# A change to a kernel

A Trainium2 kernel in raw Bass. Each change is traced through the code before it is run; then its result is given, and at the end why.

## The inputs

From the reference program:

~~~python
kernel_name = 'mk_flamingo_gated_d2_seqx_r4_74d05b'
~~~

The reference program's inputs, by name, type and shape:

~~~text
x: float32 [8, 256, 256]
ctx_512: float32 [8, 120, 128]
g_xattn: float32 [2]
g_ffn: float32 [2]
L0_xattn_Wq: float32 [256, 256]
L0_xattn_bq: float32 [256]
L0_xattn_Wk: float32 [128, 256]
L0_xattn_bk: float32 [256]
L0_xattn_Wv: float32 [128, 256]
L0_xattn_bv: float32 [256]
L0_ffn_gate_w: float32 [12, 256]
L0_ffn_expert_bias: float32 [12]
L0_ffn_w1: float32 [8, 512, 256]
L0_ffn_w2: float32 [8, 256, 512]
L1_xattn_Wq: float32 [256, 256]
L1_xattn_bq: float32 [256]
L1_xattn_Wk: float32 [128, 256]
L1_xattn_bk: float32 [256]
L1_xattn_Wv: float32 [128, 256]
L1_xattn_bv: float32 [256]
L1_xattn_Wo: float32 [256, 256]
L1_xattn_bo: float32 [256]
L1_ffn_weight: float32 [256, 256]
L1_ffn_bias: float32 [256]
~~~

## The kernel

This version passes the check below. Parts that the changes do not touch are left out, as marked.

~~~python
import itertools
from contextlib import ExitStack
import concourse.bass as bass
import numpy as np
from concourse import mybir
ALU = mybir.AluOpType
ACT = mybir.ActivationFunctionType
AX = mybir.AxisListType.X
F32, F32R, BF16, F16, I32 = (mybir.dt.float32, mybir.dt.float32r, mybir.dt.bfloat16, mybir.dt.float16,
                             mybir.dt.int32)
P = 128
B, S, D = 8, 256, 256
LK = 120
U = S // P
TILES = B * U
C = D // P
# ... lines 17 to 19 left out
CHUNK = 512
# ... lines 21 to 26 left out
HEADS, DK = 16, 16
NB = 4
# ... lines 29 to 36 left out
        self.eng, self.sem, self.tick, self.n, self.seen = eng, sem, tick, 0, 0
    def mark(self, ins):
        ins.then_inc(self.sem, 1)
        self.n = self.n + 1
        self.seen += 1
    def settle(self):
        self.eng.wait_ge(self.sem, self.n)
    def settle_apart(self):
        wait_apart(self.eng, self.sem, self.n, self.tick)
def wait(eng, sem, value):
    if not isinstance(value, int) or value > 0:
        eng.wait_ge(sem, value)
# ... lines 49 to 52 left out
def cols(i, n):
    return slice(i * n, i * n + n) if isinstance(i, int) else bass.ds(i * n, n)
def build(nc, x, ctxT, wq0T, wk0, wv0, bq0, bk0, bv0, gateT, gbias, wmoe, wq1, wk1, wv1, wo1,
          bq1, bk1, bv1, bo1, wfT, bf, gains, c_ident, c_tri, c_count, c_token, c_head, out):
    ctx = ExitStack()
    with ctx:
        HB = B // 2 * LK
        def sb(name, shape, dt=F32, stack=ctx):
            return stack.enter_context(nc.sbuf_tensor(name, shape, dt))
        def sem(name):
            return ctx.enter_context(nc.semaphore(name))
        two = [ctx.enter_context(nc.psum_tensor(f"two{i}", [P, 1024], F32)) for i in range(4)]
        bank = [two[i // 2][:, i % 2 * 512:i % 2 * 512 + 512] for i in range(8)]
        xn_d = nc.dram_tensor("xn_d", [1 + B * S, D], F32).ap()
        y_d = nc.dram_tensor("y_d", [Y_ROWS, D], F32).ap()
        x_sb = sb("x_sb", [P, TILES * D])
        ident = sb("ident", [P, P])
# ... lines 70 to 73 left out
        half = sb("half", [P, U])
# ... lines 75 to 94 left out
        bq1_sb = sb("bq1_sb", [P, C])
# ... lines 96 to 110 left out
        wq1_sb = sb("wq1_sb", [P, C, D])
# ... lines 112 to 122 left out
        before = sb("before", [P, E_FFN, E_FFN], F32, con)
# ... lines 124 to 198 left out
        sel = sb("sel", [P, NB, LK], F32R)
        kpart = sb("kpart", [P, 2, C * LK])
        know = sb("know", [P, 2, 2 * C, 2, LK], F32R)
# ... lines 202 to 205 left out
        var2 = sb("var2", [P, 2, U])
        less2 = sb("less2", [P, 2, U])
        rstd2 = sb("rstd2", [P, 2, U])
# ... lines 209 to 213 left out
        xq2 = sb("xq2", [P, 2, U, D])
        xT2 = sb("xT2", [P, C, S])
        qh = sb("qh", [P, 2, C, S], F32R)
        ql = sb("ql", [P, 2, C, S], F32R)
        nm = sb("nm", [P, U, HEADS])
        nmx = sb("nmx", [P, U, P])
        nmT = sb("nmT", [P, S], F32R)
        pT = sb("pT", [LK, C, 2, 4 * S])
        vT = sb("vT", [P, C, 2 * S])
        rsum2 = sb("rsum2", [P, C, HEADS])
        att_o = sb("att_o", [P, C, U, P])
        oT = sb("oT", [P, C, S])
# ... lines 226 to 262 left out
        (x2_ok, st2_ok, var2_ok, rstd2_ok, xn2_ok, xt_done, xt_ok, q_done, q_ok, ql_ok, kp_ok, know_ok, v_ok,
         sel_ok, s_done, max_ok, nmx_ok, nt_done, nmT_ok, st_done, e_ok, pv_done2, vT_ok, w_done, o_ok, ot_done, oT_ok,
         bo_ok, bv_done, wo_done, x3_ok, var3_ok, rstd3_ok, xn3_ok, amax_ok, vT_last, xc3_last, rowmax_ok,
         y_half, act_half, pe_half, dve_half, pool_half) = sems(
# ... lines 267 to 277 left out
        y_here = [sem(f"y_here{k}") for k in range(2)]
        stored = [sem(f"stored{k}") for k in range(4)]
        def ahead_of(i, k, n):
# ... lines 281 to 293 stand in the diff
            return two[1 + n % 3]
# ... lines 295 to 309 stand in the diff
        IN_CTX, IN_CON, IN_CST = 16 * 3, 16 * 4, 16 * 6
        block = ctx.enter_context(nc.Block())
        P1 = [("kt1", m, h) for m in range(C) for h in range(2)] + [("v1", b, 0) for b in range(B)]
# ... lines 313 to 320 left out
        def _(sp):
# ... lines 322 to 360 left out
            for u, sem_of in ((0, y_half), (1, y_here[0])):
# ... lines 362 to 372 left out
        def _(pool):
# ... lines 374 to 389 left out
            own = Chain(pool, pool_own, pool_tick)
            def root(b, rstd_t, var_t, less_t, out_sem):
                own.mark(pool.tensor_tensor(rstd_t[:, b, :], var_t[:, b, :], half[:], ALU.pow))
                own.settle()
                pool.tensor_tensor(less_t[:, b, :], less_t[:, b, :], rstd_t[:, b, :], ALU.mult).then_inc(out_sem, 1)
# ... lines 395 to 438 left out
            def inverse(rstd_t, var_t, less_t, out_sem):
                own.mark(pool.tensor_tensor(rstd_t, var_t, half[:], ALU.pow))
                own.settle()
                pool.tensor_tensor(less_t, less_t, rstd_t, ALU.mult).then_inc(out_sem, 1)
# ... lines 443 to 451 stand in the diff
                    inverse(rstd3[:, b % 2, :], var3[:, b % 2, :], less3[:, b % 2, :], rstd3_ok)
                else:
                    pool.tensor_tensor(rstd3[:, b % 2, :], var3[:, b % 2, :], half[:], ALU.pow).then_inc(rstd3_ok, 1)
            def split_keys(b):
                wait(pool, know_ok, b)
                own.mark(pool.tensor_copy(kpart[:, 0].bitcast(F32R), kt1[:, cols(b, C * LK)]))
                own.settle()
                pool.tensor_tensor(kpart[:, 1], kt1[:, cols(b, C * LK)], kpart[:, 0], ALU.subtract).then_inc(kp_ok, 1)
            def values_of(b):
                wait(pool, pv_done2, 4 * (b - 2))
                pool.tensor_copy(vnow[:, b % 3, :, 0:DK],
                                 v1[:, cols(b, D)].rearrange("p (h d) -> p h d", d=DK)).then_inc(v_ok, 1)
            pool.wait_ge(y_done, BLOCKS)
            split_keys(0)
# ... lines 466 to 482 stand in the diff
                act.dma_start(dst[:], src).then_inc(ctx_in, 16)
            for dst, src in ((wq0_sb, wq0T), (bq0_sb, bq0)):
                act.dma_start(dst[:], src).then_inc(wq_in, 16)
# ... lines 486 to 490 left out
            def copy_kt0(b):
                act.wait_ge(kt_done, b + 1)
                wait(act, kq_done, b - 1)
                for m in range(C):
                    ins = nc.scalar.activation(kt0[:, b % 2, m, :], bank[5][:, m * LK:(m + 1) * LK], ACT.Identity,
                                               bias=bk0_sb[:, m:m + 1])
                ins.then_inc(kt_ok, 1)
            def copy_xT(b):
                act.wait_ge(xT_done, b + 1)
                wait(act, scores_done, b - 1)
                nc.scalar.activation(xT[:, b % 2, :], bank[7][:], ACT.Copy).then_inc(xT_copied, 1)
# ... lines 502 to 508 left out
            def copy_probT(b):
                act.wait_ge(probT_done, b + 1)
                wait(act, pv_done, b)
                nc.scalar.activation(probT[:], bank[0][0:LK, 0:S], ACT.Copy).then_inc(probT_copied, 1)
            def norm0(b):
                act.wait_ge(rstd0_ok, b + 1)
                wait(act, xT_done, b - 1)
                for u in range(U):
                    ins = nc.scalar.activation(xq[:, b % 2, u * D:(u + 1) * D], x_sb[:, cols(2 * b + u, D)], ACT.Identity,
                                               scale=rstd0[:, b, u:u + 1], bias=less0[:, b, u:u + 1])
                ins.then_inc(xq_ready, 1)
            def norm1(b):
# ... lines 521 to 523 left out
                for u in range(U):
                    ins = nc.scalar.activation(xq1[:, b % 2, u * D:(u + 1) * D], x_sb[:, cols(2 * b + u, D)], ACT.Identity,
                                               scale=rstd1[:, b, u:u + 1], bias=less1[:, b, u:u + 1])
                ins.then_inc(xq1_ready, 1)
            def high(j):
# ... lines 529 to 532 left out
                nc.scalar.activation(wh[:, c], wl[:, c].bitcast(F32), ACT.Copy).then_inc(split_h, 1)
# ... lines 534 to 567 left out
            nc.scalar.activation(cols_are[:], count[:, 0:BLOCKS].unsqueeze(2).to_broadcast([P, BLOCKS, 2]), ACT.Copy,
                                 scale=float(P))
# ... lines 570 to 575 left out
            for n, (what, m, h) in enumerate(P1):
                act.wait_ge(p1_mm, n + 1)
                if what == "kt1":
                    half_of = kt1[:].rearrange("p (b c k) -> p b c k", b=B, c=C)[:, h * B // 2:(h + 1) * B // 2, m, :]
                    nc.scalar.activation(half_of,
                                         p1_bank(n)[:, 0:HB].rearrange("p (b k) -> p b k", k=LK), ACT.Identity,
                                         bias=bk1_sb[:, m:m + 1]).then_inc(p1_act, 1)
                else:
                    nc.scalar.activation(v1[:, m * D:(m + 1) * D], p1_bank(n)[0:LK, 0:D], ACT.Copy).then_inc(p1_act, 1)
            act.wait_ge(dif_ok, 1)
            nc.scalar.activation(ex[:], dif[:], ACT.Exp).then_inc(ex_ok, 1)
            def xh_of(i, k):
                wait(act, xgT_done, 2 * i + k + 1)
                wait(act, h_done, 2 * i + k - 1)
                nc.scalar.activation(xh[:, k, :], bank[k][:, 0:D], ACT.Copy).then_inc(xh_ok, 1)
            def th_of(i, k):
                wait(act, h_done, 2 * i + k + 1)
                wait(act, gate_ok, 2 * i + k)
                nc.scalar.activation(th[:], bank[2 + k][:], ACT.Tanh, scale=0.5).then_inc(th_ok, 1)
            def gh_of(i, k):
                wait(act, g_done, 2 * i + k + 1)
                wait(act, y_done, 2 * i + k - 1)
                nc.scalar.activation(gh[:, k, :], bank[4 + k][:], ACT.Copy).then_inc(gh_ok, 1)
            def keep_y(i, k):
                wait(act, y_done, 2 * i + k + 1)
                wait(act, y_stored[k], 16 * i)
                nc.scalar.activation(y_sb[:, k, :], bank[6 + k][:, 0:D], ACT.Copy).then_inc(y_kept, 1)
# ... lines 603 to 620 left out
            def norm2(b):
                act.wait_ge(rstd2_ok, b + 1)
                wait(act, xt_done, b - 1)
                for u in range(U):
                    ins = nc.scalar.activation(xq2[:, b % 2, u, :], x_sb[:, cols(2 * b + u, D)], ACT.Identity,
                                               scale=rstd2[:, b % 2, u:u + 1], bias=less2[:, b % 2, u:u + 1])
                ins.then_inc(xn2_ok, 1)
            def copy_xT2(b):
# ... lines 629 to 643 stand in the diff
                                     ACT.Copy).then_inc(out_sem, 1)
            def copy_q_half(u, n, q_sem, out_sem):
                act.wait_ge(q_sem, n)
                for m in range(C):
                    ins = nc.scalar.activation(qh[:, 0, m, rows(u)], bank[u][:, m * S + u * P:m * S + u * P + P], ACT.Identity,
                                               bias=bq1_sb[:, m:m + 1])
                ins.then_inc(out_sem, 1)
            def mask_keys(b):
                act.wait_ge(kp_ok, b + 1)
                wait(act, st_done, 2 * (b - 1))
                for k in range(2):
                    ins = nc.scalar.activation(know[:, b % 2, :, k, :], kpart[:].rearrange("p s (c k) -> p (s c) k", c=C),
                                               ACT.Copy, scale=kmask[:, k:k + 1])
                ins.then_inc(know_ok, 1)
            def copy_q(b):
# ... lines 659 to 675 stand in the diff
                nc.scalar.activation(vT[:, r, :], valued(b, r), ACT.Copy).then_inc(vT_ok, 1)
# ... lines 677 to 687 stand in the diff
                    t = cols(2 * b + u, D)
                    ins = nc.scalar.activation(xn_sb[:, t], x_sb[:, t], ACT.Identity, scale=rstd3[:, b % 2, u:u + 1],
                                               bias=less3[:, b % 2, u:u + 1])
                ins.then_inc(xn3_ok, 1)
            def centre_last():
                act.wait_ge(var3_ok, B)
                for u in range(U):
                    nc.scalar.activation(xn_sb[:, cols(2 * (B - 1) + u, D)], x_sb[:, cols(2 * (B - 1) + u, D)], ACT.Identity,
                                         bias=less3[:, (B - 1) % 2, u:u + 1]).then_inc(xc3_last, 1)
            def scale_last():
# ... lines 698 to 700 left out
                for u in range(U):
                    t = cols(2 * (B - 1) + u, D)
                    ins = nc.scalar.activation(xn_sb[:, t], xn_sb[:, t], ACT.Copy, scale=rstd3[:, (B - 1) % 2, u:u + 1])
                ins.then_inc(xn3_ok, 1)
# ... lines 705 to 746 stand in the diff
                if b == B - 1:
                    act.wait_ge(xn3_ok, B)
                wait(act, yt_ok, b - 2)
                nc.scalar.activation(yq[:, b % 3, :], xn_sb[:, cols(b, U * D)], ACT.Copy,
                                     scale=red[:, 6:7]).then_inc(yq_ok, 1)
            def copy_y8T(b):
                act.wait_ge(y8_done, b + 1)
                wait(act, acc_done, b - 1)
                nc.scalar.activation(y8T[:, b % 2, :], bank[2 + b % 2][:].bitcast(BF16)[:, 0:C * S],
                                     ACT.Copy).then_inc(y8T_ok, 1)
            def rescale(b):
                act.wait_ge(acc_done, b + 1)
                wait(act, of_ok, b - 1)
                nc.scalar.activation(zf[:, b % 2, :], bank[4 + b % 4][:], ACT.Copy, scale=red[:, 13:14]).then_inc(zf_ok, 1)
            def scaled_up(b):
# ... lines 762 to 764 left out
                nc.scalar.activation(ym[:, b % 2, :], xn_sb[:, cols(b, U * D)], ACT.Copy,
                                     scale=red[:, 12:13]).then_inc(ym_ok, 1)
# ... lines 767 to 800 left out
        def _(dve):
            own = Chain(dve, dve_own, dve_tick)
# ... lines 803 to 1037 left out
            def combine(b, u):
                t = cols(2 * b + u, D)
                if (b, u) == (0, 0):
                    dve.wait_ge(y_half, 16)
                else:
                    dve.wait_ge(y_here[b % 2], 16 * (b // 2 + 1))
                for k in range(2):
                    ins = dve.scalar_tensor_tensor(x_sb[:, t], yg[:, b % 2, k, u, :],
                                                   cw[:, cols((2 * b + u) + k * TILES, 1)], x_sb[:, t], ALU.mult, ALU.add)
                    if k == 0:
                        then(ins)
                ins.then_inc(x2_ok, 1)
            def stats2(b, u):
                dve.wait_ge(x2_ok, 2 * b + u + 1)
                dve.bn_stats(stat2[:, u, :], x_sb[:, cols(2 * b + u, D)]).then_inc(st2_ok, 1)
            def spread(stat_t, mean_t, var_t, less_t, out_sem):
# ... lines 1054 to 1057 left out
                dve.tensor_scalar(var_t, mean_t[:, :, 1], EPS, None, ALU.add).then_inc(out_sem, 1)
            def spread2(b):
                dve.wait_ge(st2_ok, 2 * b + 2)
                wait(dve, xn2_ok, b - 1)
                spread(stat2, mean2[:, b % 2], var2[:, b % 2, :], less2[:, b % 2, :], var2_ok)
            def spread_half(u, out_sem):
# ... lines 1064 to 1066 left out
                dve.tensor_scalar(var2[:, 0, u:u + 1], mean2[:, 0, u, 1:2], EPS, None, ALU.add).then_inc(out_sem, 1)
            def low_q_half(u, n, q_sem, out_sem):
                dve.wait_ge(q_sem, n)
                for m in range(C):
                    ins = dve.scalar_tensor_tensor(ql[:, 0, m, rows(u)], bank[u][:, m * S + u * P:m * S + u * P + P],
                                                   bq1_sb[:, m:m + 1], qh[:, 0, m, rows(u)], ALU.add, ALU.subtract)
                ins.then_inc(out_sem, 1)
# ... lines 1074 to 1080 stand in the diff
                dve.wait_ge(s_done, 2 * b + u + 1)
                src = ring(ring_of_scores(b, u) + p)[:].rearrange("p (j n) -> p j n", j=2)[:, :, 0:HG * LK]
                dve.tensor_reduce(nm[:, u, 2 * HG * p:2 * HG * (p + 1)].rearrange("p (j h) -> p j h", j=2),
                                  src.rearrange("p j (h k) -> p j h k", k=LK), AX, ALU.max, negate=True).then_inc(max_ok, 1)
            def split_max(b):
                dve.wait_ge(max_ok, 4 * b + 4)
                wait(dve, nt_done, b)
                at = nmx[:].rearrange("p u (j i) -> p (u j) i", i=2 * DK)
                src = nm[:].rearrange("p u (j i) -> p (u j) i", i=HG)
                then(dve.tensor_copy(at[:, :, 0:2 * HG:2].bitcast(F32R), src))
                dve.tensor_tensor(at[:, :, 1:2 * HG:2], src, at[:, :, 0:2 * HG:2], ALU.subtract).then_inc(nmx_ok, 1)
# ... lines 1092 to 1098 stand in the diff
            def add_attention(b):
                t = cols(b, U * D)
                dve.wait_ge(wo_done, b + 1)
                dve.wait_ge(xn2_ok, b + 1)
                dve.scalar_tensor_tensor(x_sb[:, t], projected(b), gain[:, 2:3], x_sb[:, t], ALU.mult,
                                         ALU.add).then_inc(x3_ok, 1)
            def spread3(b):
                dve.wait_ge(x3_ok, b + 1)
                wait(dve, xn3_ok, b - 1)
                for u in range(U):
                    ins = dve.bn_stats(stat3[:, u, :], x_sb[:, cols(2 * b + u, D)])
                then(ins)
                spread(stat3, mean3[:, b % 2], var3[:, b % 2, :], less3[:, b % 2, :], var3_ok)
            def largest_of(b):
                dve.wait_ge(xn3_ok, b + 1)
                dve.tensor_reduce(amx[:, b:b + 1], xn_sb[:, cols(b, U * D)], AX, ALU.max,
                                  apply_absolute_value=True).then_inc(amax_ok, 1)
# ... lines 1116 to 1135 left out
            dve.tensor_copy(sel[:], wide(own_head[:], LK)).then_inc(sel_ok, 1)
            def copy_last_values():
                dve.wait_ge(pv_done2, 4 * (B - 1) + 2)
                dve.wait_ge(w_done, 2 * (B - 2) + 1)
                dve.tensor_copy(vT[:, 0, :], valued(B - 1, 0)).then_inc(vT_last, 1)
# ... lines 1141 to 1149 left out
            def split_bf():
                dve.wait_ge(bf_in, 16)
                then(dve.tensor_scalar(bfp[:], bf_sb[:], red[0:3, 7:8], None, ALU.mult))
                then(dve.tensor_copy(bfh[:], bfp[:]))
                dve.scalar_tensor_tensor(bfn[:], bfh[:].bitcast(F32), ident[0:3, 1:2], bfp[:], ALU.mult, ALU.subtract)
            combine(0, 0)
            stats2(0, 0)
            spread_half(0, dve_half)
            combine(0, 1)
            stats2(0, 1)
# ... lines 1160 to 1166 stand in the diff
            low_q_half(1, 1, q_ok, ql_ok)
            maxima(0, 0, 0)
            maxima(0, 0, 1)
# ... lines 1170 to 1214 stand in the diff
            dve.wait_ge(red_done, 2)
            then(dve.tensor_reduce(red[:, 2:3], bank[0][:, 0:P], AX, ALU.max))
            then(dve.reciprocal(red[:, 4:5], red[:, 2:3]))
# ... lines 1218 to 1280 left out
        def _(pe):
# ... lines 1282 to 1493 left out
            with pe.Fori(1, PAIRS - 3) as i:
                pair(i)
            for i in range(PAIRS - 3, PAIRS):
# ... lines 1497 to 1503 stand in the diff
                                           xq2[:, b % 2, u, c * P:(c + 1) * P], ident[:])
                ins.then_inc(xt_done, 1)
            def transpose_half(u, n, xn_sem, out_sem):
                pe.wait_ge(xn_sem, n)
                for c in range(C):
                    ins = pe.transpose(bank[u][:, c * S + u * P:c * S + u * P + P], xq2[:, 0, u, c * P:(c + 1) * P], ident[:])
                ins.then_inc(out_sem, 1)
            def queries_half(u, n, xT_sem, out_sem):
                pe.wait_ge(xT_sem, n)
                for m in range(C):
                    for c in range(C):
# ... lines 1515 to 1537 stand in the diff
                else:
                    pe.wait_ge(ql_ok, b + 1)
                pe.wait_ge(know_ok, b + 1)
                n = ring_of_scores(b, u)
                ring_free(pe, n)
                ring_free(pe, n + 1)
                for c in range(C):
                    for i, (q, part) in enumerate(((qh, 0), (qh, 1), (ql, 0))):
                        for j in range(NB):
                            g = slice(32 * j, 32 * j + 32)
                            at = j % 2 * 512 + c * 2 * LK
                            ins = pe.matmul(ring(n + j // 2)[:, at:at + 2 * LK], q[g, b % 2, c, u * P:(u + 1) * P],
# ... lines 1550 to 1582 stand in the diff
                    wait(pe, x3_ok, b)
                for j in range(NB):
                    ins = pe.matmul(valued(b, r)[32 * j:32 * j + 32, p * S:(p + 1) * S],
                                    vnow[:, b % 3, 8 * r + 4 * p + j, :], pT[:, r, p, j * S:(j + 1) * S], start=True,
                                    stop=True, skip_group_check=True)
                ins.then_inc(pv_done2, 1)
            def transpose_values(b, r):
                if b < B - 1:
                    pe.wait_ge(vT_ok, 2 * b + r + 1)
                elif r == 0:
# ... lines 1593 to 1613 stand in the diff
                          skip_group_check=True)
            def project_half(b, u, c, last):
                ins = pe.matmul(projected(b)[:, u * D:(u + 1) * D], oT[:, c, u * P:(u + 1) * P], wo1_sb[:, c, :],
# ... lines 1617 to 1701 stand in the diff
                pe.wait_ge(y8_ok, b + 1)
                wait(pe, y8T_ok, b - 1)
                dst = bank[2 + b % 2][:].bitcast(BF16)
# ... lines 1705 to 1779 left out
~~~

## The check

Each version is built for the chip and then run in the instruction-level simulator with its race detector on. The run must end, and the outputs must be finite and agree with the reference within bounds. A version can fail by a data race, a semaphore race, a deadlock, NaN or inf, wrong values, a read of memory that it has not written, or a refusal by the build. The simulator fills memory that was never written with NaN and refuses most reads of bytes that still belong to an earlier tile. The race detector takes semaphore waits and drains, with what follows from them, as order. Queue order serves between TensorE's matmuls and transposes, except in the row-tile case below; on another engine it does not order a compute instruction's write after an earlier compute instruction's read, whatever the distance. It also counts as data races, when nothing orders them, two engines on one PSUM bank and 32-partition quadrant, reads included; two matmuls from different row tiles of one tiling mode into one bank and quadrant; and two Pool instructions in which different Q7 cores both read or both write the same 16 partitions, the cores being counted from each operand's start partition. A wait on an engine's compute instruction covers its earlier compute instructions. Most reads of SBUF or PSUM bytes last written under another tensor's name are refused, padding included.

## Change 1, to the kernel above

~~~diff
--- before.py
+++ after.py
@@ -281,13 +281,15 @@
             return i + (k + n) // 2, (k + n) % 2
         def live(i, k, n):
             return not isinstance(i, int) or 0 <= 2 * i + k + n < BLOCKS
-        RING_OF_PROJECT = 8 * (B - 1) + 4
-        def keys_of(b, r, p):
-            return two[0] if (b, r, p) == (B - 1, 1, 1) else ring(ring_of_keys(b, r) + p)
         def valued(b, r):
-            return bank[4 + r] if b == B - 1 else bank[r]
+            return bank[4 + r] if b == B - 1 else bank[1 - r]
+        def turned(b, r):
+            return {B - 1: bank[4 + r], B - 2: bank[1 - r]}.get(b, bank[1])
+        def outputs(b):
+            return {B - 1: bank[6], B - 2: bank[1]}.get(b, bank[0])
         def projected(b):
-            return {B - 2: ring(RING_OF_PROJECT)[:, 0:CHUNK], B - 1: bank[7]}.get(b, bank[1])
+            return {B - 1: bank[7], B - 2: bank[1]}.get(b, bank[0])
+        BOTH, FIRST, SECOND = slice(0, 2), slice(0, 1), slice(1, 2)
         def rows(u):
             return slice(u * P, u * P + P)
         def ring(n):
@@ -295,15 +297,11 @@
         def ring_of_scores(b, u):
             return 8 * b + 2 * u
         def ring_of_keys(b, r):
-            return 8 * b + 4 + 2 * r + (b == B - 1)
+            return 8 * b + 4 + 2 * r
         def ring_free(eng, n):
             if n >= 3:
                 b, q = (n - 3) // 8, (n - 3) % 8
-                if n - 3 == RING_OF_PROJECT:
-                    eng.wait_ge(x3_ok, B - 1)
-                elif n - 3 > RING_OF_PROJECT:
-                    eng.wait_ge(e_ok, 4 * b + q - 4)
-                elif q < 4:
+                if q < 4:
                     eng.wait_ge(max_ok, 4 * b + q + 1)
                 else:
                     eng.wait_ge(e_ok, 4 * b + q - 3)
@@ -443,9 +441,6 @@
             def root2(b):
                 pool.wait_ge(var2_ok, b + 1)
                 inverse(rstd2[:, b % 2, :], var2[:, b % 2, :], less2[:, b % 2, :], rstd2_ok)
-            def root_half(u, var_sem, out_sem):
-                pool.wait_ge(var_sem, 1)
-                pool.tensor_tensor(rstd2[:, 0, u:u + 1], var2[:, 0, u:u + 1], half[:, 0:1], ALU.pow).then_inc(out_sem, 1)
             def root3(b):
                 pool.wait_ge(var3_ok, b + 1)
                 if b < B - 1:
@@ -466,17 +461,19 @@
             pool.memset(vnow[:, :, :, DK + 1:2 * DK], 0.0)
             pool.memset(vnow[:, :, :, DK:DK + 1], 1.0)
             values_of(0)
-            root_half(0, dve_half, pool_half)
-            root_half(1, var2_ok, rstd2_ok)
-            for t in range(2, B + 4):
-                if 0 < t - 1 < B:
-                    values_of(t - 1)
-                if 0 <= t - 1 < B:
-                    root2(t - 1)
+            pool.wait_ge(dve_half, 1)
+            pool.tensor_tensor(rstd2[:, 0, 0:1], var2[:, 0, 0:1], half[:, 0:1], ALU.pow).then_inc(pool_half, 1)
+            pool.wait_ge(var2_ok, 1)
+            own.mark(pool.tensor_tensor(rstd2[:, 0, 1:2], var2[:, 0, 1:2], half[:, 0:1], ALU.pow))
+            own.settle()
+            pool.tensor_tensor(less2[:, 0, 1:2], less2[:, 0, 1:2], rstd2[:, 0, 1:2], ALU.mult).then_inc(rstd2_ok, 1)
+            for t in range(1, B + 4):
                 if 0 <= t - 4:
                     root3(t - 4)
-                if 0 < t - 1 < B:
-                    split_keys(t - 1)
+                if t < B:
+                    split_keys(t)
+                    root2(t)
+                    values_of(t)
         @block.scalar
         def _(act):
             for dst, src in ((wk0_sb, wk0), (bk0_sb, bk0)):
@@ -629,15 +626,17 @@
                 act.wait_ge(xt_done, b + 1)
                 wait(act, q_done, b)
                 nc.scalar.activation(xT2[:].rearrange("p c s -> p (c s)"), bank[0][:], ACT.Copy).then_inc(xt_ok, 1)
-            def centre_half(u, var_sem):
-                act.wait_ge(var_sem, 1)
-                nc.scalar.activation(xq2[:, 0, u, :], x_sb[:, cols(u, D)], ACT.Identity,
-                                     bias=less2[:, 0, u:u + 1]).then_inc(act_half, 1)
-            def norm_half(u, rstd_sem, out_sem):
-                act.wait_ge(rstd_sem, 1)
-                act.wait_ge(act_half, 1 + 3 * u)
-                nc.scalar.activation(xq2[:, 0, u, :], xq2[:, 0, u, :], ACT.Copy,
-                                     scale=rstd2[:, 0, u:u + 1]).then_inc(out_sem, 1)
+            def norm_first_half():
+                act.wait_ge(dve_half, 1)
+                nc.scalar.activation(xq2[:, 0, 0, :], x_sb[:, cols(0, D)], ACT.Identity,
+                                     bias=less2[:, 0, 0:1]).then_inc(act_half, 1)
+                act.wait_ge(pool_half, 1)
+                act.wait_ge(act_half, 1)
+                nc.scalar.activation(xq2[:, 0, 0, :], xq2[:, 0, 0, :], ACT.Copy, scale=rstd2[:, 0, 0:1]).then_inc(act_half, 1)
+            def norm_second_half():
+                act.wait_ge(rstd2_ok, 1)
+                nc.scalar.activation(xq2[:, 0, 1, :], x_sb[:, cols(1, D)], ACT.Identity, scale=rstd2[:, 0, 1:2],
+                                     bias=less2[:, 0, 1:2]).then_inc(xn2_ok, 1)
             def copy_xT_half(u, n, xt_sem, out_sem):
                 act.wait_ge(xt_sem, n)
                 nc.scalar.activation(xT2[:, :, rows(u)], bank[u].rearrange("p (c s) -> p c s", c=C)[:, :, rows(u)],
@@ -659,17 +658,17 @@
                 act.wait_ge(q_done, b + 1)
                 wait(act, st_done, 2 * (b - 1))
                 for m in range(C):
-                    ins = nc.scalar.activation(qh[:, b % 2, m, :], bank[0][:, m * S:(m + 1) * S], ACT.Identity,
+                    ins = nc.scalar.activation(qh[:, b % 2, m, :], bank[1][:, m * S:(m + 1) * S], ACT.Identity,
                                                bias=bq1_sb[:, m:m + 1])
                 ins.then_inc(q_ok, 1)
             def copy_max(b):
                 act.wait_ge(nt_done, b + 1)
                 wait(act, st_done, 2 * b)
-                nc.scalar.activation(nmT[:], bank[1][:, 0:S], ACT.Copy).then_inc(nmT_ok, 1)
+                nc.scalar.activation(nmT[:], bank[0][:, 0:S], ACT.Copy).then_inc(nmT_ok, 1)
             def exp_of(b, r, p):
-                act.wait_ge(st_done, 2 * b + r + 1)
+                act.wait_ge(st_done, 2 * b + r + 1 + (p if (b, r) == (B - 1, 1) else 0))
                 wait(act, pv_done2, 4 * (b - 1) + 2 * r + p + 1)
-                nc.scalar.activation(pT[:, r, p, :], keys_of(b, r, p)[0:LK, :], ACT.Exp).then_inc(e_ok, 1)
+                nc.scalar.activation(pT[:, r, p, :], ring(ring_of_keys(b, r) + p)[0:LK, :], ACT.Exp).then_inc(e_ok, 1)
             def copy_values(b, r):
                 act.wait_ge(pv_done2, 4 * b + 2 * r + 2)
                 wait(act, w_done, 2 * (b - 1) + r + 1)
@@ -677,11 +676,11 @@
             def copy_oT(b):
                 act.wait_ge(ot_done, 2 * b + 2)
                 wait(act, wo_done, b)
-                nc.scalar.activation(oT[:].rearrange("p c s -> p (c s)"), bank[1][:], ACT.Copy).then_inc(oT_ok, 1)
+                nc.scalar.activation(oT[:].rearrange("p c s -> p (c s)"), outputs(b), ACT.Copy).then_inc(oT_ok, 1)
             def copy_last_oT(r):
                 act.wait_ge(ot_done, 2 * (B - 1) + r + 1)
                 act.wait_ge(wo_done, B - 1)
-                nc.scalar.activation(oT[:, r, :], bank[6][:, r * S:(r + 1) * S], ACT.Copy).then_inc(oT_ok, 1)
+                nc.scalar.activation(oT[:, r, :], outputs(B - 1)[:, r * S:(r + 1) * S], ACT.Copy).then_inc(oT_ok, 1)
             def norm3(b):
                 act.wait_ge(rstd3_ok, b + 1)
                 for u in range(U):
@@ -705,42 +704,39 @@
             act.wait_ge(l1_in, 16 * 4)
             nc.scalar.activation(one2[:], ones[0:2, :], ACT.Copy).then_inc(one2_ok, 1)
             mask_keys(0)
-            centre_half(0, dve_half)
-            norm_half(0, pool_half, act_half)
+            norm_first_half()
             copy_xT_half(0, 1, pe_half, act_half)
-            centre_half(1, var2_ok)
-            norm_half(1, rstd2_ok, xn2_ok)
+            norm_second_half()
             copy_q_half(0, 2, pe_half, act_half)
             copy_xT_half(1, 1, xt_done, xt_ok)
             copy_q_half(1, 1, q_done, q_ok)
             norm2(1)
             for t in range(2, B + 2):
-                if 0 <= t - 1 < B:
+                if 0 <= t - 3:
+                    copy_values(t - 3, 1)
+                if t - 1 < B:
                     copy_xT2(t - 1)
-                if 0 <= t - 3 < B:
+                    mask_keys(t - 1)
+                if 0 <= t - 3:
                     copy_oT(t - 3)
-                if 0 <= t - 1 < B:
-                    mask_keys(t - 1)
-                if 0 <= t - 2 < B:
-                    copy_max(t - 2)
-                if 0 <= t - 4:
-                    norm3(t - 4)
-                if 0 <= t - 1 < B:
+                if 0 <= t - 5:
+                    norm3(t - 5)
+                copy_max(t - 2)
+                exp_of(t - 2, 0, 0)
+                if t - 1 < B:
                     copy_q(t - 1)
-                if 0 <= t - 2 < B:
-                    for r in range(C):
-                        for p in range(2):
-                            exp_of(t - 2, r, p)
-                if 0 <= t - 2 < B - 1:
+                exp_of(t - 2, 0, 1)
+                exp_of(t - 2, 1, 0)
+                exp_of(t - 2, 1, 1)
+                if t - 2 < B - 1:
                     copy_values(t - 2, 0)
-                if 0 <= t - 2 < B - 1:
-                    copy_values(t - 2, 1)
                 if t < B:
                     norm2(t)
-            norm3(B - 2)
             copy_values(B - 1, 1)
+            norm3(B - 3)
             copy_last_oT(0)
             copy_last_oT(1)
+            norm3(B - 2)
             centre_last()
             scale_last()
             def scaled(b):
@@ -1074,7 +1070,7 @@
             def low_q(b):
                 dve.wait_ge(q_ok, b + 1)
                 for m in range(C):
-                    ins = dve.scalar_tensor_tensor(ql[:, b % 2, m, :], bank[0][:, m * S:(m + 1) * S], bq1_sb[:, m:m + 1],
+                    ins = dve.scalar_tensor_tensor(ql[:, b % 2, m, :], bank[1][:, m * S:(m + 1) * S], bq1_sb[:, m:m + 1],
                                                    qh[:, b % 2, m, :], ALU.add, ALU.subtract)
                 ins.then_inc(ql_ok, 1)
             def maxima(b, u, p):
@@ -1092,7 +1088,7 @@
             def divide(b, r):
                 dve.wait_ge(w_done, 2 * b + r + 1)
                 wait(dve, ot_done, 2 * (b - 1) + r + 1)
-                at = valued(b, r).rearrange("p (h d) -> p h d", d=2 * DK)
+                at = turned(b, r).rearrange("p (h d) -> p h d", d=2 * DK)
                 then(dve.reciprocal(rsum2[:, r, :], at[:, :, DK]))
                 dve.tensor_tensor(att_o[:, r].rearrange("p u (h d) -> p (u h) d", d=DK), at[:, :, 0:DK],
                                   wide(rsum2[:, r, :], DK), ALU.mult).then_inc(o_ok, 1)
@@ -1160,7 +1156,7 @@
             spread_half(1, var2_ok)
             combine(1, 0)
             combine(1, 1)
-            low_q_half(0, 5, act_half, dve_half)
+            low_q_half(0, 4, act_half, dve_half)
             stats2(1, 0)
             stats2(1, 1)
             spread2(1)
@@ -1170,45 +1166,44 @@
             maxima(0, 1, 0)
             maxima(0, 1, 1)
             split_max(0)
-            for u in range(U):
-                combine(2, u)
-                stats2(2, u)
-            for t in range(3, B + 2):
-                if 0 <= t - 1 < B:
-                    spread2(t - 1)
-                if 0 <= t - 2 < B:
-                    low_q(t - 2)
+            for t in range(2, B + 1):
                 if t < B:
                     combine(t, 0)
-                if 0 <= t - 4 < B:
-                    add_attention(t - 4)
+                    combine(t, 1)
+                    stats2(t, 0)
+                if 0 <= t - 4:
                     spread3(t - 4)
-                if 0 <= t - 2 < B:
-                    maxima(t - 2, 0, 0)
-                    maxima(t - 2, 0, 1)
-                if 0 <= t - 3 < B:
-                    divide(t - 3, 0)
-                    divide(t - 3, 1)
-                if 0 <= t - 2 < B:
-                    maxima(t - 2, 1, 0)
-                    maxima(t - 2, 1, 1)
-                    split_max(t - 2)
+                low_q(t - 1)
                 if t < B:
-                    stats2(t, 0)
-                    combine(t, 1)
                     stats2(t, 1)
                 if 0 <= t - 5:
                     largest_of(t - 5)
+                if t < B:
+                    spread2(t)
+                if 0 <= t - 3:
+                    add_attention(t - 3)
+                maxima(t - 1, 0, 0)
+                maxima(t - 1, 0, 1)
+                divide(t - 2, 0)
+                if t == B:
+                    divide(t - 2, 1)
+                maxima(t - 1, 1, 0)
+                if t < B:
+                    divide(t - 2, 1)
+                maxima(t - 1, 1, 1)
+                split_max(t - 1)
+            spread3(B - 3)
+            largest_of(B - 4)
+            split_bf()
             add_attention(B - 2)
             spread3(B - 2)
-            split_bf()
-            largest_of(B - 3)
             copy_last_values()
             divide(B - 1, 0)
             divide(B - 1, 1)
-            largest_of(B - 2)
+            largest_of(B - 3)
             add_attention(B - 1)
             spread3(B - 1)
+            largest_of(B - 2)
             largest_of_last()
             dve.wait_ge(amax_ok, B + 1)
             dve.tensor_reduce(red[:, 0:1], amx[:], AX, ALU.max, apply_absolute_value=True).then_inc(red_ok, 1)
@@ -1497,7 +1492,7 @@
                 pair(i)
             def transpose_x(b):
                 pe.wait_ge(xn2_ok, b + 1)
-                wait(pe, o_ok, 2 * (b - 2) + 1)
+                wait(pe, vT_ok, 2 * (b - 1))
                 for c in range(C):
                     for u in range(U):
                         ins = pe.transpose(bank[0][:, c * S + u * P:c * S + u * P + P],
@@ -1515,23 +1510,24 @@
                         ins = pe.matmul(bank[u][:, m * S + u * P:m * S + u * P + P], wq1_sb[:, c, m * P:(m + 1) * P],
                                         xT2[:, c, rows(u)], start=(c == 0), stop=(c == C - 1))
                 ins.then_inc(out_sem, 1)
-            def unread(n, width):
+            def unread(n, width, at=2):
                 for _ in range(n):
-                    pe.matmul(bank[2][:, 0:width], wq1_sb[:, 0, 0:P], wq1_sb[:].rearrange("p c n -> p (c n)")[:, 0:width],
+                    pe.matmul(bank[at][:, 0:width], wq1_sb[:, 0, 0:P], wq1_sb[:].rearrange("p c n -> p (c n)")[:, 0:width],
                               start=True, stop=True)
             def transpose_max(b):
                 pe.wait_ge(nmx_ok, b + 1)
-                wait(pe, oT_ok, b)
-                for u in range(U):
-                    ins = pe.transpose(bank[1][:, u * P:(u + 1) * P], nmx[:, u, :], ident[:])
+                wait(pe, oT_ok, min(b, B - 2))
+                for u in range(U):
+                    ins = pe.transpose(bank[0][:, u * P:(u + 1) * P], nmx[:, u, :], ident[:])
                 ins.then_inc(nt_done, 1)
-            def queries(b):
+            def queries(b, m):
                 pe.wait_ge(xt_ok, b + 1)
-                for m in range(C):
-                    for c in range(C):
-                        ins = pe.matmul(bank[0][:, m * S:(m + 1) * S], wq1_sb[:, c, m * P:(m + 1) * P], xT2[:, c, :],
-                                        start=(c == 0), stop=(c == C - 1))
-                ins.then_inc(q_done, 1)
+                wait(pe, o_ok, 2 * (b - 1))
+                for c in range(C):
+                    ins = pe.matmul(bank[1][:, m * S:(m + 1) * S], wq1_sb[:, c, m * P:(m + 1) * P], xT2[:, c, :],
+                                    start=(c == 0), stop=(c == C - 1))
+                if m == C - 1:
+                    ins.then_inc(q_done, 1)
             def scores(b, u):
                 if (b, u) == (0, 0):
                     pe.wait_ge(dve_half, 2)
@@ -1550,33 +1546,35 @@
                                             know[g, b % 2, part * C + c].rearrange("p k n -> p (k n)"),
                                             start=(i == 0), stop=(i == 2), skip_group_check=True)
                 ins.then_inc(s_done, 1)
-            def scores_by_key(b, r):
+            def products_by_key(b, r, k, i, tiles):
+                for j in range(2 * tiles.start, 2 * tiles.stop):
+                    g = slice(32 * j, 32 * j + 32)
+                    at = j % 2 * 512 + k * S
+                    w, a = ((know[g, b % 2, r, k, :], qh[g, b % 2, r, :]),
+                            (know[g, b % 2, C + r, k, :], qh[g, b % 2, r, :]),
+                            (know[g, b % 2, r, k, :], ql[g, b % 2, r, :]),
+                            (sel[g, 2 * r + k, :], nmT[g, :]))[i]
+                    ins = pe.matmul(ring(ring_of_keys(b, r) + j // 2)[0:LK, at:at + S], w, a, start=(i == 0 and k == 0),
+                                    stop=(i == 3), skip_group_check=True)
+                return ins
+            def scores_by_key(b, r, tiles=BOTH):
                 pe.wait_ge(ql_ok, b + 1)
                 pe.wait_ge(know_ok, b + 1)
-                n = ring_of_keys(b, r)
-                ring_free(pe, n)
-                if (b, r) != (B - 1, 1):
-                    ring_free(pe, n + 1)
-                for maxima in (False, True):
-                    if maxima:
-                        pe.wait_ge(nmT_ok, b + 1)
-                    for k in range(2):
-                        for i in (3,) if maxima else range(3):
-                            for j in range(NB):
-                                g = slice(32 * j, 32 * j + 32)
-                                at = j % 2 * 512 + k * S
-                                w, a = ((know[g, b % 2, r, k, :], qh[g, b % 2, r, :]),
-                                        (know[g, b % 2, C + r, k, :], qh[g, b % 2, r, :]),
-                                        (know[g, b % 2, r, k, :], ql[g, b % 2, r, :]),
-                                        (sel[g, 2 * r + k, :], nmT[g, :]))[i]
-                                ins = pe.matmul(keys_of(b, r, j // 2)[0:LK, at:at + S], w, a, start=(i == 0 and k == 0),
-                                                stop=(i == 3), skip_group_check=True)
+                for n in range(tiles.start, tiles.stop):
+                    ring_free(pe, ring_of_keys(b, r) + n)
+                for k in range(2):
+                    for i in range(3):
+                        products_by_key(b, r, k, i, tiles)
+            def less_maxima(b, r, tiles=BOTH):
+                pe.wait_ge(nmT_ok, b + 1)
+                for k in range(2):
+                    ins = products_by_key(b, r, k, 3, tiles)
                 ins.then_inc(st_done, 1)
             def values(b, r, p):
                 pe.wait_ge(e_ok, 4 * b + 2 * r + p + 1)
                 pe.wait_ge(v_ok, b + 1)
                 if b == B - 1:
-                    pe.wait_ge(e_ok, 4 * b + 1)
+                    pe.wait_ge(e_ok, 4 * b + 2)
                 elif r == 0:
                     pe.wait_ge(ql_ok, b + 2)
                 else:
@@ -1593,21 +1591,21 @@
                     pe.wait_ge(vT_last, 1)
                 else:
                     pe.wait_ge(vT_ok, 2 * (B - 1) + 1)
+                if r == 1 and b < B - 2:
+                    pe.wait_ge(o_ok, 2 * b + 1)
                 for u in range(U):
                     for p in range(2):
-                        ins = pe.transpose(valued(b, r)[:, (2 * u + p) * P:(2 * u + p + 1) * P],
+                        ins = pe.transpose(turned(b, r)[:, (2 * u + p) * P:(2 * u + p + 1) * P],
                                            vT[:, r, p * S + u * P:p * S + u * P + P], ident[:])
                 ins.then_inc(w_done, 1)
             def transpose_o(b, r):
-                pe.wait_ge(o_ok, 2 * b + 2)
-                for u in range(U):
-                    ins = pe.transpose(bank[1][:, r * S + u * P:r * S + u * P + P], att_o[:, r, u, :], ident[:])
-                ins.then_inc(ot_done, 1)
-            def transpose_last_o(r):
-                pe.wait_ge(o_ok, 2 * (B - 1) + r + 1)
-                pe.wait_ge(e_ok, 4 * (B - 1) + 2)
-                for u in range(U):
-                    ins = pe.transpose(bank[6][:, r * S + u * P:r * S + u * P + P], att_o[:, r, u, :], ident[:])
+                pe.wait_ge(o_ok, 2 * b + r + 1)
+                if b < B - 2:
+                    pe.wait_ge(xt_ok, b + 3)
+                elif b == B - 1:
+                    pe.wait_ge(e_ok, 4 * b + 3)
+                for u in range(U):
+                    ins = pe.transpose(outputs(b)[:, r * S + u * P:r * S + u * P + P], att_o[:, r, u, :], ident[:])
                 ins.then_inc(ot_done, 1)
             def start_projection(b):
                 pe.matmul(projected(b), one2[:], bo2[:].unsqueeze(1).to_broadcast([2, U, D]), start=True, stop=False,
@@ -1617,85 +1615,91 @@
                                 start=False, stop=last, skip_group_check=True)
                 if last:
                     ins.then_inc(wo_done, 1)
-            def project(b):
-                pe.wait_ge(oT_ok, b + 1)
-                if b < B - 2:
-                    pe.wait_ge(nmT_ok, b + 2)
-                else:
-                    ring_free(pe, RING_OF_PROJECT)
-                start_projection(b)
-                for u in range(U):
-                    for c in range(C):
-                        project_half(b, u, c, u == U - 1 and c == C - 1)
+            def project(b, u):
+                if u == 0:
+                    pe.wait_ge(oT_ok, b + 1)
+                    if b < B - 2:
+                        pe.wait_ge(nmT_ok, b + 2)
+                    start_projection(b)
+                for c in range(C):
+                    project_half(b, u, c, u == U - 1 and c == C - 1)
             pe.wait_ge(l1_in, 16 * 4)
             pe.wait_ge(y_kept, BLOCKS)
-            unread(4, C * D)
             for c in range(C):
                 ins = pe.matmul(bank[1][0:2, 0:D], bv1_sb[:, c:c + 1].to_broadcast([P, 2]), wo1_sb[:, c, :], start=c == 0,
                                 stop=c == C - 1)
             ins.then_inc(bv_done, 1)
+            unread(8, C * D)
+            pe.wait_ge(y_half, 16)
+            unread(4, C * D)
+            pe.wait_ge(dve_half, 1)
+            unread(3, C * D)
+            transpose_half(0, 2, act_half, pe_half)
+            unread(2, D)
+            queries_half(0, 3, act_half, pe_half)
+            transpose_half(1, 1, xn2_ok, xt_done)
+            unread(3, D)
+            queries_half(1, 1, xt_ok, q_done)
             pe.wait_ge(sel_ok, 1)
             pe.wait_ge(one2_ok, 1)
             pe.wait_ge(bo_ok, 1)
-            unread(3, C * D)
-            pe.wait_ge(y_half, 16)
-            unread(2, C * D)
-            pe.wait_ge(dve_half, 1)
-            unread(1, C * D)
-            transpose_half(0, 2, act_half, pe_half)
-            unread(1, D)
-            queries_half(0, 3, act_half, pe_half)
-            transpose_half(1, 1, xn2_ok, xt_done)
-            unread(1, D)
-            queries_half(1, 1, xt_ok, q_done)
-            for t in range(1, B + 1):
-                if 0 <= t - 1 < B:
-                    scores(t - 1, 0)
-                if 0 <= t - 2 < B:
+            scores(0, 0)
+            unread(4, D, 0)
+            for t in range(1, B):
+                if 0 <= t - 2:
                     values(t - 2, 1, 0)
                     values(t - 2, 1, 1)
                     transpose_values(t - 2, 0)
+                scores(t - 1, 1)
+                transpose_x(t)
+                if 0 <= t - 2:
                     transpose_values(t - 2, 1)
-                if 0 <= t - 1 < B:
-                    scores(t - 1, 1)
-                if t < B:
-                    transpose_x(t)
-                if 0 <= t - 2 < B:
                     transpose_o(t - 2, 0)
+                scores_by_key(t - 1, 0)
+                if 0 <= t - 2:
                     transpose_o(t - 2, 1)
-                if t == B:
-                    pe.wait_ge(oT_ok, B - 1)
-                    ring_free(pe, RING_OF_PROJECT)
-                    start_projection(B - 2)
-                    for c in range(C):
-                        project_half(B - 2, 0, c, False)
-                if t < B:
-                    queries(t)
-                if 0 <= t - 1 < B:
-                    transpose_max(t - 1)
-                    scores_by_key(t - 1, 0)
-                    if t == B:
-                        for c in range(C):
-                            project_half(B - 2, 1, c, c == C - 1)
-                if 0 <= t - 2 < B - 2:
-                    project(t - 2)
-                if 0 <= t - 1 < B:
-                    scores_by_key(t - 1, 1)
-                    values(t - 1, 0, 0)
-                    values(t - 1, 0, 1)
-            values(B - 1, 1, 0)
+                queries(t, 0)
+                transpose_max(t - 1)
+                queries(t, 1)
+                less_maxima(t - 1, 0)
+                if 0 <= t - 2:
+                    project(t - 2, 0)
+                scores_by_key(t - 1, 1)
+                less_maxima(t - 1, 1)
+                if 0 <= t - 2:
+                    project(t - 2, 1)
+                values(t - 1, 0, 0)
+                scores(t, 0)
+                values(t - 1, 0, 1)
+            values(B - 2, 1, 0)
+            values(B - 2, 1, 1)
+            transpose_values(B - 2, 0)
+            scores(B - 1, 1)
+            transpose_values(B - 2, 1)
+            scores_by_key(B - 1, 0)
+            transpose_o(B - 2, 0)
+            transpose_o(B - 2, 1)
+            project(B - 2, 0)
+            transpose_max(B - 1)
+            project_half(B - 2, 1, 0, False)
+            less_maxima(B - 1, 0)
+            scores_by_key(B - 1, 1, FIRST)
+            less_maxima(B - 1, 1, FIRST)
+            project_half(B - 2, 1, 1, True)
+            scores_by_key(B - 1, 1, SECOND)
+            less_maxima(B - 1, 1, SECOND)
+            for r in range(C):
+                for p in range(2):
+                    values(B - 1, r, p)
             transpose_values(B - 1, 0)
-            values(B - 1, 1, 1)
-            transpose_last_o(0)
             transpose_values(B - 1, 1)
-            pe.wait_ge(oT_ok, B)
+            transpose_o(B - 1, 0)
             start_projection(B - 1)
-            project_half(B - 1, 0, 0, False)
-            project_half(B - 1, 1, 0, False)
-            transpose_last_o(1)
-            pe.wait_ge(oT_ok, B + 1)
-            project_half(B - 1, 0, 1, False)
-            project_half(B - 1, 1, 1, True)
+            transpose_o(B - 1, 1)
+            for r in range(C):
+                pe.wait_ge(oT_ok, B + r)
+                for u in range(U):
+                    project_half(B - 1, u, r, r == C - 1 and u == U - 1)
             whole(0, 2, 0)
             pe.wait_ge(wf8_ok, 1)
             def turn(b):
~~~

### Trace

1. Hunks in order.
 - Helpers: `valued` becomes bank[1-r], `turned` and `outputs` are new, `projected` is bank 0 (bank 1 at B-2, bank 7 at B-1), and ring_of_keys(7,1) moves from 61 to 62. `ring_free` loses its projection case.
 - Pool: the root of half 1 now also forms less2*rstd2; the loop order is root3, split_keys, root2, values_of.
 - ACT: first halves are rewritten, q is read from bank 1 and max from bank 0, exp(7,1,1) waits st_done 17, `copy_last_oT` reads outputs(7), and the loop is reordered.
 - DVE: low_q reads bank 1, divide reads `turned`, low_q_half waits act_half 4, and the loop is reordered.
 - PE: transpose_x waits vT_ok; queries, scores_by_key and project are split; transpose_o absorbs transpose_last_o; loop and tail are rewritten.

2. Does the start still count right? act_half goes 1 and 2 in `norm_first_half`, 3 in copy_xT_half(0), 4 in copy_q_half(0). PE waits 2 then 3, DVE waits 4, and pe_half gives 1 and 2. All match. `less2[:, 0, 1:2]` is multiplied after `own.settle()` and read after rstd2_ok 1. `unread(4, D, 0)` overwrites bank 0 after scores(0,0), which waited dve_half 2, so both bank 0 readers are finished.

3. The bo_ok wait moved behind transpose_half(1), which writes bank 1, where the bv sums lie. Their reader is in left-out lines, so nothing is decided there. If it sits on DVE ahead of spread_half(1), var2_ok through xn2_ok orders it.

4. Middle trip, PE t=4, bank 0.
 - values(2,1,*) wait x3_ok 2, so add_attention(1) has read the projection.
 - transpose_x(4) waits vT_ok 6, after copy_values(2,1).
 - transpose_o(2,0) waits xt_ok 5.
 - transpose_max(3) waits oT_ok 3.
 - project(2,0) waits nmT_ok 4 and starts a fresh group; nothing else enters bank 0 before project(2,1).
 Every handover in bank 0 carries a wait.

5. Same trip, bank 1. transpose_values(2,0) waits vT_ok 5. transpose_values(2,1) waits vT_ok 6 and o_ok 5. queries(4,0) waits o_ok 6. values(3,0,0) waits ql_ok 5, which follows copy_q(4) through q_ok. Bank 1 is clean.

6. Can t=4 lock?
 - scores(3,1) on rings 26 and 27 needs e_ok 12 and max_ok 13; maxima(3,0,0) precedes divide(2,0) on DVE.
 - scores_by_key(3,0) needs max_ok 15; before that maximum DVE needs w_done 5, issued earlier on PE.
 - ACT runs copy_max(3), exp(3,0,0), copy_q(4); PE issues queries(4,1) and less_maxima(3,0) before anything that needs copy_q(4).
 - scores_by_key(3,1) needs e_ok 13, which is that first exp.
 No cycle appears.

7. Pool and the norm loop. split_keys(t) needs know_ok t, from mask_keys(t-1) one ACT trip earlier. values_of(t) needs pv_done2 4(t-2), the last use of that vnow slot. spread3(t-4) needs xn3_ok t-5. largest_of(t-5) needs xn3_ok t-4, already implied by low_q(t-1), since norm3(t-5) precedes copy_q(t-1). No stall follows.

8. PE tail for b=6. turned(6,1) is bank 0 and outputs(6) is bank 1. transpose_values(6,1) waits vT_ok 14. DVE at t=8 runs both divides before maxima(7,1,0), and both transposes come ahead of scores_by_key(7,0). transpose_o(6,1) waits o_ok 14, which frees bank 0 for transpose_max(7). project(6,0) waits oT_ok 7 before it overwrites bank 1. This holds.

9. Keys of b=7. Rings 60, 61, 62, 63 are two[1], two[2], two[3], two[1]. The second half waits ring_free(63), e_ok 29, so exp(7,0,0) has read two[1]. st_done runs 15, 16, 17 and the exps wait 15, 15, 16, 17. Values in banks 4 and 5 wait e_ok 30. Outputs in bank 6 wait e_ok 31, so exp(7,1,0) has read two[3]; bank 7 is covered by the same wait.

10. Bank 6 has two producer phases and two consumer phases. ACT: `act.wait_ge(ot_done, 2 * (B - 1) + r + 1)`, then an activation from `outputs(B - 1)[:, r * S:(r + 1) * S]`. For r=0 it starts after ot_done 15 and reads bank 6 columns 0:256 on all partitions. PE issues `transpose_o(B - 1, 0)`, `start_projection(B - 1)`, `transpose_o(B - 1, 1)`, and the last writes bank 6 columns 256:512 on all partitions. What holds that write until the read ends?

11. Waits inside transpose_o(7,1): o_ok 16 and e_ok 31; the xt_ok branch is not taken. e_ok 31 comes from an ACT exp before the copy. o_ok 16 comes from divide(7,1), which waits w_done 16 and ot_done 14. w_done 16 comes from transpose_values(7,1), issued before transpose_o(7,0), waiting on vT_ok 15, an ACT copy earlier than copy_last_oT(0). DVE before divide(7,1) has divide(7,0), copy_last_values and add_attention(6), none after oT_ok 8. `start_projection` waits on nothing.

12. The first `pe.wait_ge(oT_ok, B + r)` stands in the loop after both transposes. The removed tail had `pe.wait_ge(oT_ok, B)` before start_projection and transpose_last_o(1), and that wait went with it. In the other direction, ACT's r=0 read waits 15, not 16. The pair is unordered both ways.

13. Disjoint columns do not help: the Trainium skill's PSUM page says a TensorE write and a ScalarE read in one bank and 32-partition quadrant collide even on disjoint columns. Later counts are sound: oT_ok reaches 9, wo_done 8 and vT_ok 15, and all largest_of calls remain.

14. No lock, bad index or stale value appears in the printed lines. The certain fault is the unordered pair in bank 6 at b=7: copy_last_oT(0) reading against transpose_o(7,1) writing. A detector that takes only waits and drains, with what follows from them, as order between engines should report it as a data race, a PSUM bank conflict.

Verdict before the run: it fails with a data race (chance of passing: 4 in 100).

### Result

The version failed with a data race.

~~~text
PsumBankConflict: PSUM bank conflict (core 0): PE WRITE(two3) and the earlier Activation READ(two3) both use PSUM bank 6, partitions 0-31, and nothing orders them: the earlier instruction is Activation instruction #434 and engine PE is only synchronized with Activation instructions through #431.
Prior Instruction I-1459 : ACT Activation wait:S[wo_done]>=7 out=[dt.float32@oT_set:[[512, 128], [1, 256]]] in=[dt.float32@two3_set:[[1024, 128], [1, 256]], 0, 1, 0] func=ActivationFunctionType.Copy  update:S[oT_ok]++1
Current Instruction I-5786 :  PE Matmult wait:S[e_ok]>=31 out=[dt.float32@two3_set+256:[[1024, 128], [1, 128]]] in=[dt.float32@ident_set:[[128, 128], [1, 128]], dt.float32@att_o_set+256:[[512, 128], [1, 128]]] start_tensor_calc=True stop_tensor_calc=True is_transpose=True tile_size=(128, 128) tile_position=(0, 0) 
~~~

## Trying a fix

Steps 10 to 13 found this fault. The message's PE write is `transpose_o(B - 1, 1)` after `e_ok` 31, in columns from 256 of bank 6; the earlier Activation read, #434, is `copy_last_oT(0)` at `wo_done` 7. PE has synchronized only through #431. The write needs `oT_ok` 8.

~~~diff
--- before.py
+++ after.py
@@ -1696,4 +1696,5 @@
             transpose_o(B - 1, 0)
             start_projection(B - 1)
+            pe.wait_ge(oT_ok, B)
             transpose_o(B - 1, 1)
             for r in range(C):
~~~

`copy_oT` adds seven to `oT_ok` and `copy_last_oT(0)` the eighth, so the wait for B puts its read of bank 6 before the write. That copy needs `ot_done` 15 and `wo_done` 7, both produced earlier on PE, and the `norm3` ahead of it needs nothing from the second transpose, so no lock appears. The remaining risk is a fault hidden later, or the moved `bo_ok` wait, whose bank 1 reader is not printed. Chance of passing: 88 in 100.

The patched version passed the check.

The pass confirms that the wait for `oT_ok` B orders the bank 6 read before the write without a deadlock in the simulator; it was not run on a chip. The patch cures the fault and keeps the change's order of calls. It gives up the overlap of `copy_last_oT(0)` with the second transpose. The `bo_ok` doubt rested on a left-out reader; the pass settles it for the simulator. No other printed place needs mending.

## Why change 1 failed

The deciding rule is that a TensorE write and a ScalarE read of one PSUM bank and quadrant need an order between them even at disjoint columns; it comes from the check and from the Trainium skill's PSUM page. In the passing kernel `pe.wait_ge(oT_ok, B)` stood before `transpose_last_o(1)` and gave that order. By that page a chip raises `PSUM_COLLISION`, and colliding reads mostly return wrong data if the accesses overlap.

The trace in hindsight. Steps 10 to 13 decided it and hold. Step 1 has a false number: by the old formula `8 * b + 4 + 2 * r + (b == B - 1)`, ring_of_keys(7,1) was 63, so it moves from 63 to 62, while ring_of_keys(7,0) moves from 61 to 60. Step 9 uses the right new rings, so the verdict is untouched. Step 3 rested on the left-out reader of the bv sums, and said so. The pass of the patched version settles that doubt for the simulator, and likewise supports the checks of startup, middle trips and deadlock in steps 2 and 4 to 9, whose lines it keeps. The trace named no second fault, and the run showed none.

To carry over. When a change reorders the accesses of two engines to one PSUM bank and quadrant, trace the later access's waits back to the increment of the earlier access or of a compute instruction or an explicit drain behind it on the same engine. Here that is the ACT copy between two PE transposes. Separate columns of the bank do not make it safe.
